# A change to a kernel

A Trainium2 kernel in raw Bass. Each change is traced through the code before it is run; then its result is given, and at the end why.

## The inputs

From the reference program:

~~~python
kernel_name = 'mk_seq_preln_d1_jaxref_r4_7a8758'
~~~

The reference program's inputs, by name, type and shape:

~~~text
L0_attn_x_bld: float32 [2, 2048, 256]
L0_attn_Wq: float32 [256, 16, 64]
L0_attn_Wkv_down: float32 [256, 64]
L0_attn_Wk_up: float32 [64, 16, 64]
L0_attn_Wv_up: float32 [64, 16, 64]
L0_attn_Wout: float32 [16, 64, 256]
L0_ffn_router_W: float32 [2, 256, 6]
L0_ffn_router_b: float32 [2, 6]
L0_ffn_gate_bias: float32 [2, 6]
L0_ffn_exp_Wup: float32 [6, 256, 256]
L0_ffn_exp_bup: float32 [6, 256]
L0_ffn_exp_Wg: float32 [6, 256, 256]
L0_ffn_exp_bg: float32 [6, 256]
L0_ffn_exp_Wdown: float32 [6, 256, 256]
L0_ffn_exp_bdown: float32 [6, 256]
L0_ffn_share_Wup: float32 [256, 512]
L0_ffn_share_bup: float32 [512]
L0_ffn_share_Wg: float32 [256, 256]
L0_ffn_share_bg: float32 [256]
L0_ffn_share_Wdown: float32 [256, 256]
L0_ffn_share_bdown: float32 [256]
L0_ffn_norm_w: float32 [2, 256]
~~~

## The kernel

This version passes the check below. Parts that the changes do not touch are left out, as marked.

~~~python
from contextlib import ExitStack
import numpy as np
import concourse.bass as bass
from concourse import mybir
F32 = mybir.dt.float32
F32R = mybir.dt.float32r
ALU = mybir.AluOpType
ACT = mybir.ActivationFunctionType
AX = mybir.AxisListType
P = 128
B, L, D = 2, 2048, 256
H, HD, LD = 16, 64, 64
E, I = 6, 256
# ... lines 14 to 17 left out
TPB = BLK // P
QB = L // BLK
KT = L // P
PAIRS = H // 2
NBLK = B * QB
# ... lines 23 to 25 left out
DMA = 16
SCORE_STEPS = [(qb, kt) for qb in range(QB) for kt in range(TPB * (qb + 1))]
MAX_STEPS = [(TPB * qb + j, c) for qb in range(QB) for j in range(TPB) for c in range(qb + 1)]
STEPS = len(SCORE_STEPS)
# ... lines 30 to 44 left out
        S = {n: ctx.enter_context(nc.semaphore("w_" + n)) for n in names}
# ... lines 46 to 50 left out
        ps = T["ps"]
# ... lines 52 to 181 left out
        S = {n: ctx.enter_context(nc.semaphore("a_" + n)) for n in names}
# ... lines 183 to 194 left out
        sums = sb("sums", [P, QB, TPB])
# ... lines 196 to 201 left out
        ps, xh, xl, kh, kl, va, vc = (T[k] for k in ("ps", "xt_hi", "xt_lo", "k_hi", "k_lo", "v_hi", "v_lo"))
# ... lines 203 to 287 left out
                def turn(p, more, first=False):
                    for half in range(2):
                        for qb in range(QB):
                            divide(p, half, qb)
                            if half or qb:
                                store(p, half - (qb == 0), (qb - 1) % QB)
                            elif not first:
                                store(p - 1, 1, QB - 1)
                            if more and (half, qb) == (0, 2):
                                stage(p + 2, FIRST_JOBS + NJOBS * p + 8)
# ... lines 298 to 542 left out
                def turn(p, first, last):
                    for s in range(2 * STEPS):
                        if not ON_DVE[s]:
                            make_lo(pool, p, s, first, S["lo_pool"])
                        for n, (_, head, qb) in splits_at(s, last):
                            split_lo(head % 2, qb, FIRST_SPLITS + NSPLITS * p + n,
                                     POOL_LOS * p + los_before(s + 1, False))
# ... lines 550 to 700 left out
        "ps": ctx.enter_context(nc.psum_tensor("ps", [P, 8, BLK], F32)),
# ... lines 702 to 711 left out
        "xt_hi": sb("xt_hi", [P, DT, L], F32R), "xt_lo": sb("xt_lo", [P, DT, L], F32R),
# ... lines 713 to 717 left out
JT = QB * TPB
TILES = (TOP * L - E) // P + E
SLOTS = TILES * P
# ... lines 721 to 726 stand in the diff
# ... lines 727 to 733 left out
                 "counts", "counted", "assign", "slots", "tiles",
# ... lines 735 to 742 left out
        S = {n: ctx.enter_context(nc.semaphore("f_" + n)) for n in names}
        ps, ident = W["ps"], W["ident"]
# ... lines 745 to 751 left out
        xcur, yg, x1t, wk = F["xcur"], F["yg"], F["x1t"], F["wk"]
        staging = xcur[:, 1].rearrange("p q j d -> p (q j d)").rearrange("p (s n) -> p s n", s=2)
        y_raw = yg[:, :].rearrange("p (k n) -> p k n", n=BLK)
        gath = yg[:, :].rearrange("p (k a d) -> p k a d", a=2, d=D)
# ... lines 756 to 762 left out
# ... lines 763 to 769 stand in the diff
# ... lines 770 to 782 left out
        with nc.Block() as block:
            @block.sync
            def _(sp):
# ... lines 786 to 800 left out
                def store_acc(r):
                    sp.wait_ge(S["acc"], 2 * r + 2)
                    sp.dma_start(acc_dram[r], accw[:, :, :]).then_inc(S["acc_stored"], DMA)
# ... lines 804 to 824 left out
                def load_tile(t):
# ... lines 826 to 832 stand in the diff
# ... lines 833 to 835 left out
                def store_tile(t):
                    b, s = t // TILES % 2, t % TILES
                    sp.wait_ge(S["t_out"], t + 1)
                    sp.dma_start(e_slots[b][s * P:(s + 1) * P, :], eo[:, t % 4]).then_inc(S[f"eo_stored{t % 4}"], DMA)
                def load_acc(r):
# ... lines 841 to 847 stand in the diff
                        sp.wait_ge(S["scaled"], TPB * (r - 1))
                    elif r >= 10:
                        sp.wait_ge(S[f"stored{r % 2}"], DMA * TPB * ((r - 10) // 2 + 1))
# ... lines 851 to 856 stand in the diff
                        sp.dma_start(out_v[r - 8][:, j, :], accr[:, r % 2, j, :]).then_inc(S[f"stored{r % 2}"], DMA)
# ... lines 858 to 861 left out
                up, down = stage_parts(1)
# ... lines 863 to 885 left out
                for r in blocks(0):
# ... lines 887 to 896 left out
# ... lines 897 to 910 stand in the diff
# ... lines 911 to 925 left out
# ... lines 926 to 939 stand in the diff
                    sp.wait_ge(S[f"stored{k}"], DMA * TPB * 4)
            @block.tensor
            def _(pe):
                def project(r):
# ... lines 944 to 947 left out
                    for pair in range(PAIRS):
                        pe.wait_ge(S["y_hi"], PAIRS * r + pair + 1)
                        pe.wait_ge(S["y_lo_odd" if pair % 2 else "y_lo_even"], PAIRS // 2 * r + pair // 2 + 1)
                        for j in range(TPB):
                            for n, (a, b) in enumerate(((y_hi, 0), (y_hi, 1), (y_lo, 0))):
                                mm = pe.matmul(ps[:, j // 2, (j % 2) * D:(j % 2 + 1) * D], a[:, pair % 4, j * P:(j + 1) * P],
# ... lines 954 to 965 stand in the diff
                            pe.wait_ge(S["x_norm"], TPB * r + j + 1)
                        else:
                            pe.wait_ge(S["scaled"], TPB * (r - 8) + j + 1)
                        for dt in range(DT):
                            mm = pe.transpose(ps[:, T_BANK + dt, j * P:(j + 1) * P], xcur[:, b, q, j, dt * P:(dt + 1) * P], ident[:, :])
                    mm.then_inc(S["turned"], 1)
                def route(r):
# ... lines 973 to 977 left out
                    for j in range(TPB):
                        terms = [(x, b, dt) for x, b in ((0, 0), (0, 1), (1, 0)) for dt in range(DT)]
                        for n, (x, b, dt) in enumerate(terms):
# ... lines 981 to 989 stand in the diff
                            pe.wait_ge(S["gated"], 4 * r + k - 1)
# ... lines 991 to 1006 left out
                        mm.then_inc(S["up"], 1)
# ... lines 1008 to 1017 stand in the diff
                        pe.wait_ge(S["bias_sum"], r + 2)
                    for m in range(2):
                        pe.wait_ge(S["g_hi"], 2 * r + m + 1)
                        pe.wait_ge(S["g_lo"], 2 * r + m + 1)
                    for j in range(TPB):
                        terms = [(g, b, it) for g, b in ((0, 0), (0, 1), (1, 0)) for it in range(2)]
                        for n, (g, b, it) in enumerate(terms):
                            mm = pe.matmul(ps[:, DOWN_BANK + j // 2, (j % 2) * D:(j % 2 + 1) * D], gg[:, g, it, j * P:(j + 1) * P],
                                           sdn[:, b, it, :], start=n == 0, stop=n == len(terms) - 1)
# ... lines 1027 to 1037 stand in the diff
                    pe.wait_ge(S["small_in"], small_total)
# ... lines 1039 to 1049 left out
                def make_experts(r):
# ... lines 1051 to 1055 left out
                    for k in range(2):
# ... lines 1057 to 1063 left out
                        for it in range(2):
                            mm = pe.matmul(ps[0:E, DOWN_BANK, 0:D], W["exp_up_bias"][:, it, e, :], gate[:, it, :],
                                           start=k == 0 and it == 0, stop=k == 1 and it == 1)
# ... lines 1067 to 1082 stand in the diff
                    if s == 0:
                        pe.wait_ge(S["tiles"], g + 1)
# ... lines 1085 to 1091 stand in the diff
                        mm = pe.transpose(ps[:, TX + t % 2, dt * P:(dt + 1) * P], xg[:, t % 4, dt * P:(dt + 1) * P], ident[:, :])
# ... lines 1093 to 1108 left out
                def turn_gated(t):
                    pe.wait_ge(S["t_g"], t + 1)
                    if t % (2 * TILES) >= 2:
                        pe.wait_ge(S["t_glo"], t - 1)
# ... lines 1113 to 1119 stand in the diff
                def tile_down(t):
                    pe.wait_ge(S["t_ghi"], t + 1)
                    pe.wait_ge(S["t_glo"], t + 1)
# ... lines 1123 to 1137 left out
                def tiles(c):
                    first, end = 2 * TILES * c, 2 * TILES * (c + 1)
                    turn_tile(first)
                    turn_tile(first + 1)
# ... lines 1142 to 1147 stand in the diff
                            turn_gated(t - 1)
# ... lines 1149 to 1165 stand in the diff
                    i = pair // 2
                    act.wait_ge(S[f"y_in{i % 2}"], DMA * (2 * r + i // 2 + 1))
                    if PAIRS * r + pair >= 4:
                        act.wait_ge(S["proj"], PAIRS * r + pair - 3)
# ... lines 1170 to 1175 stand in the diff
                    act.wait_ge(S["up"], 4 * r + k + 1)
                    if r:
                        act.wait_ge(S["g_sum"], 2 * r)
                    act.activation(ss[:, k, :], ps[:, 2 * (k % 2) + 1, :], ACT.Silu,
                                   bias=W["share_b_gate2"][:, k:k + 1]).then_inc(S["silu"], 1)
# ... lines 1181 to 1183 left out
                def g_hi(r):
                    for m in range(2):
                        act.wait_ge(S["g_sum"], 2 * r + m + 1)
                        if r:
                            act.wait_ge(S["down"], 2 * r)
                        act.activation(gg[:, 0, m, :], g0[:, m, :], ACT.Copy).then_inc(S["g_hi"], 1)
# ... lines 1190 to 1216 left out
                def block_of(r):
# ... lines 1218 to 1230 stand in the diff
# ... lines 1231 to 1251 left out
                def tile_out(t):
                    act.wait_ge(S["t_down"], t + 1)
                    if t >= 4:
# ... lines 1255 to 1261 stand in the diff
                        act.wait_ge(S["squared"], u)
                    act.activation(F["junk"][:, :], accr[:, u // 4 % 2, u % 4, :], ACT.Square,
                                   accum_out=F["sums"][:, u // 4 % 2, u % 4:u % 4 + 1]).then_inc(S["squared"], 1)
# ... lines 1265 to 1296 left out
                for r in blocks(1):
                    if 9 <= r < 13:
                        for u in range(16 + 4 * (r - 9), 20 + 4 * (r - 9)):
# ... lines 1300 to 1306 stand in the diff
# ... lines 1307 to 1313 left out
                def g_lo(r):
                    for m in range(2):
                        pool.wait_ge(S["g_hi"], 2 * r + m + 1)
                        pool.tensor_tensor(gg[:, 1, m, :], g0[:, m, :], f32(gg[:, 0, m, :]), ALU.subtract).then_inc(S["g_lo"], 1)
                def scatter(g, n):
                    b, j, k = g % 2, n // 2, n % 2
                    if n == 0:
                        pool.wait_ge(S["slots"], g + 1)
                    if g == 0 and n == 0:
# ... lines 1323 to 1336 stand in the diff
                def rms(r):
                    pool.wait_ge(S["scale_var"], r + 1)
                    if r >= 2:
                        pool.wait_ge(S["scaled"], TPB * (r - 1))
                    pool.tensor_tensor(F["rms"][:, r % 2, :], F["rms_var"][:, :], W["minus_half"][:, :], ALU.pow).then_inc(S["scale"], 1)
                def block_of(r):
# ... lines 1343 to 1346 left out
                    if r + 2 < 8:
# ... lines 1348 to 1358 stand in the diff
                    if g in (0, 2):
                        for k in range((n[q] + n[q + 1]) // 2, n[q + 1]):
                            scatter(g, k)
                    if 8 <= r < 12:
                        for u in range(16 + 4 * (r - 8), 20 + 4 * (r - 8)):
                            gather(u)
                def tiles(c):
# ... lines 1366 to 1376 stand in the diff
                    rms(8 * c + 3)
# ... lines 1378 to 1389 left out
                pool.affine_select(out=W["before"][:, :], in_=W["before"][:, :], compare_op=ALU.is_gt, fill=0.0,
                                   base=0, pattern=[[1, P]], channel_multiplier=-1).then_inc(S["filled"], 1)
# ... lines 1392 to 1399 left out
# ... lines 1400 to 1409 stand in the diff
# ... lines 1410 to 1413 left out
                def residual(r):
                    dve.wait_ge(S[f"x_in{r % 2}"], DMA * (r // 2 + 1))
                    for k in range(2):
                        dve.wait_ge(S["proj"], PAIRS * r + PAIRS)
                        two = x1t[:, r % 2, 2 * k:2 * k + 2, :]
# ... lines 1419 to 1438 left out
                def xt_lo(r):
                    for dt in range(DT):
                        dve.wait_ge(S["xt_hi"], 2 * r + dt + 1)
                        dve.tensor_tensor(xt[:, 1, dt, :], ps[:, T_BANK + dt, :], f32(xt[:, 0, dt, :]), ALU.subtract).then_inc(S["xt_lo"], 1)
# ... lines 1443 to 1460 left out
                    dve.tensor_tensor(eq[:, :, :, :], eq[:, :, :, :], W["earlier"][:, :, :, :], ALU.mult).then_inc(S["route"], 1)
# ... lines 1462 to 1475 left out
                def weigh(r):
                    b, q = part(r)
                    js = slice(TPB * q, TPB * (q + 1))
                    dve.wait_ge(S["tanh"], r + 1)
                    dve.tensor_scalar(F["mix"][:, b, 0, js], F["tanh"][:, :], 0.5, 0.5, ALU.mult, ALU.add).then_inc(S["route"], 1)
# ... lines 1481 to 1524 stand in the diff
                    out = g0[:, k, :] if k < 2 else ss[:, k, :]
                    if k < 2 and r:
                        dve.wait_ge(S["g_lo"], 2 * r - 1 + k)
                    if k == 0 and r == 8:
                        for i in range(4):
                            dve.wait_ge(S[f"eo_stored{i}"], DMA * len([t for t in range(2 * TILES) if t % 4 == i]))
                    dve.scalar_tensor_tensor(out=out, in0=ps[:, 2 * (k % 2), :], scalar=W["share_b_up2"][:, k:k + 1], in1=ss[:, k, :],
                                             op0=ALU.add, op1=ALU.mult).then_inc(S["gated"], 1)
                def add_gated(r, m):
                    dve.wait_ge(S["gated"], 4 * r + 3 + m)
# ... lines 1535 to 1545 stand in the diff
                    up, down = stage_parts(1)
                    dve.wait_ge(S["w_hi"], 1)
                    dve.tensor_tensor(sup[:, 1, 0].rearrange("p n t i -> p (n t i)"), up.rearrange("p n t i -> p (n t i)"),
# ... lines 1549 to 1579 left out
                def bias_lo():
                    dve.wait_ge(S["bias_hi"], 1)
                    dve.tensor_tensor(W["bias"][32:32 + E, :], W["exp_biases"][:, :], f32(W["bias"][0:E, :]), ALU.subtract).then_inc(S["bias_lo"], 1)
# ... lines 1583 to 1592 stand in the diff
                    row = accr[:, u // 4 % 2, u % 4, :]
                    dve.wait_ge(S["add_a"], u + 1)
                    dve.scalar_tensor_tensor(out=row, in0=gath[:, u % 4, 1, :], scalar=F["mix"][:, g % 2, 1, j:j + 1], in1=row,
                                             op0=ALU.mult, op1=ALU.add).then_inc(S["add_b"], 1)
                def variance(r):
                    dve.wait_ge(S["squared"], TPB * (r + 1))
                    if r:
                        dve.wait_ge(S["scale"], r)
                    dve.tensor_scalar(F["rms_var"][:, :], F["sums"][:, r % 2, :], 1.0 / D, RMS_EPS, ALU.mult, ALU.add).then_inc(S["scale_var"], 1)
                def normalize(r):
                    b, q = part(r)
                    c = r // 8
                    dve.wait_ge(S["scale"], r + 1)
                    for j in range(TPB):
                        row = accr[:, r % 2, j, :]
                        out = row if c else xcur[:, b, q, j, :]
                        dve.scalar_tensor_tensor(out=out, in0=row, scalar=F["rms"][:, r % 2, j:j + 1], in1=W["norm_w"][:, c, :],
                                                 op0=ALU.mult, op1=ALU.mult).then_inc(S["scaled"], 1)
                    if c:
                        dve.wait_ge(S[f"x1_in{r % 2}"], DMA * ((r - 8) // 2 + 1))
                        for j in range(TPB):
                            row = accr[:, r % 2, j, :]
                            dve.wait_ge(S["scaled"], TPB * r + j + 1)
                            dve.tensor_tensor(row, row, x1t[:, r % 2, j, :], ALU.add).then_inc(S["out_ready"], 1)
                def block_of(r):
# ... lines 1618 to 1627 left out
# ... lines 1628 to 1643 stand in the diff
# ... lines 1644 to 1646 left out
                    if r == 2:
# ... lines 1648 to 1656 stand in the diff
                    dve.wait_ge(S["t_hi"], t + 1)
                    dve.tensor_tensor(tx[:, t % 2, 1].rearrange("p t n -> p (t n)"), ps[:, TX + t % 2, 0:D],
                                      f32(tx[:, t % 2, 0].rearrange("p t n -> p (t n)")), ALU.subtract).then_inc(S["t_lo"], 1)
# ... lines 1660 to 1663 left out
                    dve.tensor_tensor(eg[:, t % 2, :], ps[:, TU + t % 2, 0:I], es[:, t % 2, :], ALU.mult).then_inc(S["t_g"], 1)
# ... lines 1665 to 1668 left out
                def tiles(c):
# ... lines 1670 to 1672 left out
# ... lines 1673 to 1682 stand in the diff
                            add_second(u)
                            if u % 4 == 0 and u % JT:
# ... lines 1685 to 1714 left out
                xt_lo(8)
# ... lines 1716 to 1727 stand in the diff
# ... lines 1728 to 1733 left out
def build_mixture(nc, W, w, y_dram, out):
# ... lines 1735 to 1737 left out
    x1_dram = nc.dram_tensor("x1_kept", [NBLK, P, TPB, D], F32).ap()
    with ExitStack() as ctx:
        def sb(name, shape, dt=F32):
            return ctx.enter_context(nc.sbuf_tensor(name, shape, dt))
        W = dict(W)
# ... lines 1743 to 1752 left out
        W["earlier"] = sb("earlier", [P, TPB, E, E])
        W["before"], W["all"] = sb("before", [P, P]), sb("all", [P, P])
        W["count"], W["steps"], W["own"] = sb("count", [P, TILES]), sb("steps", [P, JT]), sb("own", [P, 1])
        F = {"yy": sb("yy", [P, 2, 4, BLK], F32R), "xt": sb("xt", [P, 2, DT, BLK], F32R), "gg": sb("gg", [P, 2, 2, BLK], F32R),
             "pick": sb("pick", [P, 2, TILES], F32R),
             "xcur": sb("xcur", [P, 2, QB, TPB, D]), "yg": sb("yg", [P, 4 * BLK]), "x1t": sb("x1t", [P, 2, TPB, D]),
# ... lines 1759 to 1761 left out
             "sums": sb("sums_sq", [P, 2, TPB]), "rms": sb("rms", [P, 2, TPB]), "rms_var": sb("rms_var", [P, TPB]),
# ... lines 1763 to 1765 left out
             "first": sb("first", [P, 2, JT, E]), "second": sb("second", [P, 2, JT, E]), "chosen": sb("chosen", [P, 2, JT, E]),
             "mix": sb("mix", [P, 2, 2, JT]), "ranks": sb("ranks", [P, 2, JT * E]),
             "run0": sb("run0", [P, 24, E]), "run1": sb("run1", [P, 24, E]),
             "large": sb("large", [P, E, JT]), "ntile": sb("ntile", [P, E]), "lower": sb("lower", [P, E, E]),
             "base_t": sb("base_t", [P, E]), "base_s": sb("base_s", [P, E]), "place": sb("place", [P, JT, E]),
             "picked": sb("picked", [P, JT, E]), "slot_f": sb("slot_f", [P, 2, JT]), "slot_i": sb("slot_i", [P, 2, 2, JT], I32),
             "over": sb("over", [P, TILES, E - 1]), "tile_f": sb("tile_f", [P, TILES]), "tile_i": sb("tile_i", [P, 2, TILES], I32),
# ... lines 1773 to 1828 left out
~~~

## The check

Each version is built for the chip and then run in the instruction-level simulator with its race detector on. The run must end, and the outputs must be finite and agree with the reference within bounds. A version can fail by a data race, a semaphore race, a deadlock, NaN or inf, wrong values, a read of memory that it has not written, or a refusal by the build. The simulator fills memory that was never written with NaN and refuses most reads of bytes that still belong to an earlier tile. The race detector takes semaphore waits and drains, with what follows from them, as order. Queue order serves between TensorE's matmuls and transposes, except in the row-tile case below; on another engine it does not order a compute instruction's write after an earlier compute instruction's read, whatever the distance. It also counts as data races, when nothing orders them, two engines on one PSUM bank and 32-partition quadrant, reads included; two matmuls from different row tiles of one tiling mode into one bank and quadrant; and two Pool instructions in which different Q7 cores both read or both write the same 16 partitions, the cores being counted from each operand's start partition. A wait on an engine's compute instruction covers its earlier compute instructions. Most reads of SBUF or PSUM bytes last written under another tensor's name are refused, padding included.

## Change 1, to the kernel above

~~~diff
--- before.py
+++ after.py
@@ -721,6 +721,7 @@
 PREP = ["share_up", "share_gate0", "share_gate1", "share_down"] + [f"{k}{e}" for e in range(E) for k in ("up", "gate")] + [
     f"down{e}" for e in range(E)]
 SPLIT = {name: n + 1 for n, name in enumerate(PREP)}
+LATE = (14, 15)
 def build_tokens(nc, W, F, w, x_v, out_v, y_v, x_slots, e_slots, acc_dram, x1_dram):
     with ExitStack() as ctx:
         names = ["small_in", "stage0", "stage1", "filled", "zeroed", "cleared",
@@ -763,7 +764,7 @@
         xt, gg, accw, accr = F["xt"], F["gg"], F["accw"], F["accr"]
         sup, sdn, wu = W["sup"], W["sdn"], W["wu"]
         full = slice(None)
-        T_BANK, DOWN_BANK = 6, 4
+        T_BANK, DOWN_BANK, COUNT_BANK = 6, 4, 2
         TU, TX, TG, TD = 0, 2, 4, 6
         small = ["router_b", "gate_bias", "norm_w", "exp_biases", "exp_up_bias", "share_b_down", "share_b_up", "share_b_gate"]
         small_total = DMA * (len(small) + ROUNDS)
@@ -826,7 +827,7 @@
                     if t % TILES == 0:
                         sp.wait_ge(S[f"scattered{t // TILES}"], DMA * 2 * JT)
                     if t % (2 * TILES) == 0:
-                        last = 8 * (t // (2 * TILES)) + 8
+                        last = LATE[0] if t else 8
                         sp.wait_ge(S["gated"], 4 * last)
                         sp.wait_ge(S["g_sum"], 2 * last)
                     if t >= 4:
@@ -841,7 +842,7 @@
                     if r == 0:
                         sp.wait_ge(S["acc_stored"], DMA * 8)
                     elif r == 8:
-                        sp.wait_ge(S["acc_stored"], DMA * 16)
+                        sp.wait_ge(S["acc_stored"], DMA * LATE[0])
                         sp.wait_ge(S["x1_stored0"], DMA * 4)
                         sp.wait_ge(S["x1_stored1"], DMA * 4)
                     if 2 <= r < 10:
@@ -851,6 +852,9 @@
                     sp.dma_start(accr[:, r % 2], acc_dram[r]).then_inc(S[f"acc_in{r % 2}"], DMA)
                     if r >= 8:
                         sp.dma_start(x1t[:, r % 2], x1_dram[r - 8]).then_inc(S[f"x1_in{r % 2}"], DMA)
+                def load_x1(r):
+                    sp.wait_ge(S[f"stored{r % 2}"], DMA * TPB * ((r - 10) // 2 + 1))
+                    sp.dma_start(x1t[:, r % 2], x1_dram[r - 8]).then_inc(S[f"x1_in{r % 2}"], DMA)
                 def store_out(r):
                     for j in range(TPB):
                         sp.wait_ge(S["out_ready"], TPB * (r - 8) + j + 1)
@@ -897,14 +901,17 @@
                     if r in (0, 1):
                         load_expert(2 * r + 2)
                         load_expert(2 * r + 3)
+                    if r:
+                        store_acc(r - 1)
                     if r == 6:
                         for e in range(E):
                             load_down(e)
-                    store_acc(r)
                 def tiles(c):
                     first = 2 * TILES * c
                     for t in range(first, first + 3):
                         load_tile(t)
+                    if c == 0:
+                        store_acc(7)
                     for t in range(first, first + 2 * TILES):
                         if t + 3 < first + 2 * TILES:
                             load_tile(t + 3)
@@ -926,14 +933,15 @@
                 for r in blocks(1):
                     if r < 12:
                         load_acc(r - 4)
-                    store_acc(r)
+                    if r - 1 in range(8, 14):
+                        store_acc(r - 1)
                 tiles(1)
                 load_acc(12)
                 load_acc(13)
                 store_out(12)
-                load_acc(14)
+                load_x1(14)
                 store_out(13)
-                load_acc(15)
+                load_x1(15)
                 store_out(14)
                 store_out(15)
                 for k in range(2):
@@ -954,12 +962,14 @@
                                                nn[:, b, pair, :], start=pair == 0 and n == 0 and j % 2 == 0,
                                                stop=pair == PAIRS - 1 and n == 2, skip_group_check=True)
                         mm.then_inc(S["proj"], 1)
-                def turn(r):
+                def turn(r, n):
                     if r == 8:
                         pe.wait_ge(S["t_out"], 2 * TILES)
-                    elif r:
-                        pe.wait_ge(S["logits"], r)
-                        pe.wait_ge(S["xt_lo"], 2 * r)
+                    elif n == 16:
+                        pe.wait_ge(S["t_out"], 4 * TILES)
+                    elif n:
+                        pe.wait_ge(S["logits"], min(n, 16))
+                        pe.wait_ge(S["xt_lo"], 2 * n)
                     b, q = part(r)
                     for j in range(TPB):
                         if r < 8:
@@ -981,9 +991,18 @@
                             mm = pe.matmul(ps[:, T_BANK, j * 8:j * 8 + E], xt[:, x, dt, j * P:(j + 1) * P],
                                            W["router"][:, b, c, dt, :], start=n == 0, stop=n == len(terms) - 1)
                     mm.then_inc(S["routed"], 1)
-                def shared_up(r):
-                    for k in range(4):
+                def shared_up(r, ks):
+                    for k in ks:
                         n, m = k // 2, k % 2
+                        if r in LATE and k == 0:
+                            pe.wait_ge(S["xt_hi"], 2 * r + 6)
+                            pe.wait_ge(S["xt_lo"], 2 * r + 6)
+                        if r == LATE[0] and k == 0:
+                            pe.wait_ge(S["t_g"], 4 * TILES)
+                        if r == LATE[0] and k == 1:
+                            pe.wait_ge(S["t_lo"], 4 * TILES)
+                        if k == 1 and r and r % QB == 0:
+                            pe.wait_ge(S["counted"], r // QB)
                         if k >= 2:
                             pe.wait_ge(S["gated"], 4 * r + k - 1)
                         elif r:
@@ -1008,10 +1027,10 @@
                 def shared_down(r):
                     if r == 8:
                         pe.wait_ge(S["t_glo"], 2 * TILES)
+                    elif r == LATE[0]:
+                        pe.wait_ge(S["t_glo"], 4 * TILES)
                     elif r:
                         pe.wait_ge(S["acc"], 2 * r)
-                    if r % QB == QB - 1:
-                        pe.wait_ge(S["counted"], r // QB + 1)
                     if r == 0:
                         pe.wait_ge(S["share_bias"], 1)
                     if r < 3:
@@ -1027,11 +1046,11 @@
                         if j % 2:
                             mm.then_inc(S["down"], 1)
                 def count(g):
-                    pe.wait_ge(S["acc"], 2 * (QB * g + QB - 1))
+                    pe.wait_ge(S["gated"], 4 * min(QB * g + QB, LATE[0]))
                     pe.wait_ge(S["route"], ROUTE_STEPS * (QB * g + QB - 1) + 9)
                     mask = F["chosen"][:, g % 2].rearrange("p j e -> p (j e)")
-                    pe.matmul(ps[:, DOWN_BANK, 0:JT * E], W["before"][:, :], mask, start=True, stop=True)
-                    pe.matmul(ps[:, DOWN_BANK, JT * E:2 * JT * E], W["all"][:, :], mask, start=True, stop=True).then_inc(S["counts"], 1)
+                    pe.matmul(ps[:, COUNT_BANK, 0:JT * E], W["before"][:, :], mask, start=True, stop=True)
+                    pe.matmul(ps[:, COUNT_BANK, JT * E:2 * JT * E], W["all"][:, :], mask, start=True, stop=True).then_inc(S["counts"], 1)
                 def make_shared():
                     up_t, gate = stage_parts(0)
                     pe.wait_ge(S["stage0"], 2 * DMA)
@@ -1067,16 +1086,22 @@
                         mm.then_inc(S["made"], 1)
                 def block_of(r):
                     route(r)
-                    shared_up(r)
+                    if r not in LATE:
+                        shared_up(r, range(3))
+                    if r == LATE[0]:
+                        shared_down(r - 1)
                     if (r + 1) % 8:
-                        turn(r + 1)
+                        turn(r + 1, r + 1)
+                    if r not in LATE:
+                        shared_up(r, (3,))
+                        if r % 8:
+                            shared_down(r - 1)
                     if r + 2 < 8:
                         project(r + 2)
                     if r < 3:
                         make_experts(r)
                     if r % QB == QB - 1:
                         count(r // QB)
-                    shared_down(r)
                 expert = {}
                 def turn_tile(t):
                     g, s = t // TILES, t % TILES
@@ -1085,7 +1110,9 @@
                     if t >= 2:
                         pe.wait_ge(S["t_lo"], t - 1)
                     if t == 2 * TILES:
-                        pe.wait_ge(S["gated"], 4 * 16)
+                        pe.wait_ge(S["gated"], 4 * LATE[0])
+                    if t % (2 * TILES) == 0:
+                        pe.wait_ge(S["counted"], t // TILES + 2)
                     expert[t] = pe.value_load(F["tile_i"][0:1, g % 2, s:s + 1], min_val=0, max_val=E - 1)
                     pe.wait_ge(S[f"xg_in{t % 4}"], DMA * (t // 4 + 1))
                     for dt in range(DT):
@@ -1113,7 +1140,7 @@
                     elif t < 2:
                         pe.wait_ge(S["acc"], 2 * 8)
                     else:
-                        pe.wait_ge(S["acc"], 2 * 16)
+                        pe.wait_ge(S["acc"], 2 * LATE[0])
                     for it in range(2):
                         mm = pe.transpose(ps[:, TG + t % 2, it * P:(it + 1) * P], eg[:, t % 2, it * P:(it + 1) * P], ident[:, :])
                     mm.then_inc(S["t_turned"], 1)
@@ -1142,6 +1169,8 @@
                     for t in range(first, end + 2):
                         if t < end:
                             tile_up(t)
+                        if t == 0:
+                            shared_down(7)
                         if t - 2 >= first:
                             tile_down(t - 2)
                         if first <= t - 1 < end:
@@ -1149,17 +1178,25 @@
                         if t + 2 < end:
                             turn_tile(t + 2)
                 project(0)
-                turn(0)
+                turn(0, 0)
                 make_shared()
                 project(1)
                 for r in blocks(0):
                     block_of(r)
                 pe.wait_ge(S["bias_lo"], 1)
                 tiles(0)
-                turn(8)
+                turn(8, 8)
                 for r in blocks(1):
                     block_of(r)
                 tiles(1)
+                turn(14, 16)
+                shared_up(14, range(3))
+                turn(15, 17)
+                shared_up(14, (3,))
+                shared_up(15, (0, 1))
+                shared_down(14)
+                shared_up(15, (2, 3))
+                shared_down(15)
             @block.scalar
             def _(act):
                 def split_y(r, pair):
@@ -1170,6 +1207,12 @@
                     act.activation(y_hi[:, pair % 4, :], y_raw[:, pair % 4, :], ACT.Copy).then_inc(S["y_hi"], 1)
                 def xt_hi(r):
                     act.wait_ge(S["turned"], r + 1)
+                    if r == 17:
+                        act.wait_ge(S["up"], 4 * 15)
+                    elif r < 15:
+                        act.wait_ge(S["up"], 4 * r)
+                    else:
+                        act.wait_ge(S["routed"], r)
                     for dt in range(DT):
                         act.activation(xt[:, 0, dt, :], ps[:, T_BANK + dt, :], ACT.Copy).then_inc(S["xt_hi"], 1)
                 def silu(r, k):
@@ -1218,13 +1261,16 @@
                     if r + 2 < 8:
                         for pair in range(4):
                             split_y(r + 2, pair)
-                    silu(r, 0)
+                    if r not in LATE:
+                        silu(r, 0)
                     tanh(r)
-                    for k in range(1, 4):
-                        silu(r, k)
-                    g_hi(r)
+                    if r not in LATE:
+                        for k in range(1, 4):
+                            silu(r, k)
                     if (r + 1) % 8:
                         xt_hi(r + 1)
+                    if r not in LATE:
+                        g_hi(r)
                     if r + 2 < 8:
                         for pair in range(4, PAIRS):
                             split_y(r + 2, pair)
@@ -1255,7 +1301,10 @@
                         act.wait_ge(S[f"eo_stored{t % 4}"], DMA * (t // 4))
                     act.activation(eo[:, t % 4, :], ps[:, TD + t % 2, 0:D], ACT.Copy).then_inc(S["t_out"], 1)
                 def square(u):
-                    act.wait_ge(S["add_b"], u + 1)
+                    if u // TPB in LATE:
+                        act.wait_ge(S["acc"], u // 2 + 1)
+                    else:
+                        act.wait_ge(S["add_b"], u + 1)
                     if u >= 8:
                         act.wait_ge(S["scale_var"], u // TPB - 1)
                     if u:
@@ -1300,7 +1349,23 @@
                             square(u)
                     block_of(r)
                 tiles(1)
-                for u in range(48, 64):
+                xt_hi(16)
+                silu(14, 0)
+                silu(14, 1)
+                silu(14, 2)
+                silu(14, 3)
+                xt_hi(17)
+                for u in range(48, 52):
+                    square(u)
+                silu(15, 0)
+                silu(15, 1)
+                g_hi(14)
+                for u in range(52, 56):
+                    square(u)
+                silu(15, 2)
+                silu(15, 3)
+                g_hi(15)
+                for u in range(56, 64):
                     square(u)
             @block.gpsimd
             def _(pool):
@@ -1323,14 +1388,14 @@
                         pool.wait_ge(S["cleared"], 2 * DMA)
                     pool.indirect_dma_start(out=x_slots[b], out_offset=bass.IndirectOffsetOnAxis(F["slot_i"][:, b, k, j:j + 1], axis=0),
                                             in_=xcur[:, b, j // TPB, j % TPB, :], in_offset=None).then_inc(S[f"scattered{g}"], DMA)
-                def gather(u):
+                def gather(u, ks=(0, 1)):
                     g, j = u // JT, u % JT
-                    if j == 0:
+                    if j == 0 and 0 in ks:
                         for k in range(4):
                             pool.wait_ge(S[f"eo_stored{k}"], DMA * len([t for t in range(TILES * (g + 1)) if t % 4 == k]))
                     if u >= 4:
                         pool.wait_ge(S["add_b"], u - 3)
-                    for k in range(2):
+                    for k in ks:
                         pool.indirect_dma_start(out=gath[:, u % 4, k, :], out_offset=None, in_=e_slots[g % 2],
                                                 in_offset=bass.IndirectOffsetOnAxis(F["slot_i"][:, g % 2, k, j:j + 1], axis=0)
                                                 ).then_inc(S[f"gathered{u % 4}"], DMA)
@@ -1348,11 +1413,12 @@
                         y_lo_odd(r + 2, 1)
                         y_lo_odd(r + 2, 3)
                     g, q = r // QB - 1, r % QB
-                    n = [0, 8, 20, 32, 32]
+                    n = [0, 8, 20, 32, 32] if r < 8 else [0, 14, 26, 32, 32]
                     if g in (0, 2):
                         for k in range(n[q], (n[q] + n[q + 1]) // 2):
                             scatter(g, k)
-                    g_lo(r)
+                    if r not in LATE:
+                        g_lo(r)
                     if r + 2 < 8:
                         y_lo_odd(r + 2, 5)
                         y_lo_odd(r + 2, 7)
@@ -1366,11 +1432,14 @@
                     first = 2 * TILES * c
                     for t in range(first, first + 2 * TILES):
                         i = t - first
-                        if 2 <= i < 34:
-                            scatter(2 * c + 1, i - 2)
-                        k = i - TILES
-                        if k >= 2 and k % 2 == 0 and (k - 2) // 2 < JT:
-                            gather(32 * c + (k - 2) // 2)
+                        for n in range(2 * JT):
+                            if 5 + n - n // 6 == i:
+                                pool.wait_ge(S["t_up"], t)
+                                scatter(2 * c + 1, n)
+                        k = i - TILES - 2
+                        if 0 <= k < 2 * JT:
+                            pool.wait_ge(S["t_up"], t)
+                            gather(32 * c + k // 2, (k % 2,))
                         r = norm_at(t + 1, c)
                         if r is not None:
                             rms(r)
@@ -1400,10 +1469,19 @@
                 for r in blocks(1):
                     block_of(r)
                 tiles(1)
-                for u in range(48, 64):
+                for u in range(48, 54):
                     gather(u)
-                    if u % 4 == 3 and u >= 55:
-                        rms(u // 4 - 1)
+                rms(12)
+                g_lo(14)
+                for u in range(54, 58):
+                    gather(u)
+                rms(13)
+                for u in range(58, 60):
+                    gather(u)
+                g_lo(15)
+                for u in range(60, 64):
+                    gather(u)
+                rms(14)
                 rms(15)
             @block.vector
             def _(dve):
@@ -1481,44 +1559,49 @@
                     dve.tensor_scalar(F["mix"][:, b, 1, js], F["tanh"][:, :], -0.5, 0.5, ALU.mult, ALU.add).then_inc(S["route"], 1)
                 def take_counts(g):
                     dve.wait_ge(S["counts"], g + 1)
-                    dve.tensor_copy(F["ranks"][:, :, :].rearrange("p a n -> p (a n)"), ps[:, DOWN_BANK, 0:2 * JT * E]).then_inc(S["counted"], 1)
-                def assign(g):
-                    b = g % 2
-                    base = ASSIGN_STEPS * g
-                    def done(ins, n):
-                        ins.then_inc(S["assign"], 1)
-                        dve.wait_ge(S["assign"], base + n)
+                    dve.tensor_copy(F["ranks"][:, :, :].rearrange("p a n -> p (a n)"), ps[:, COUNT_BANK, 0:2 * JT * E]).then_inc(S["counted"], 1)
+                def assigned(g, n, ins):
+                    ins.then_inc(S["assign"], 1)
+                    dve.wait_ge(S["assign"], ASSIGN_STEPS * g + n)
+                def total_before(g):
                     runs = [F["run0"], F["run1"]]
-                    local = F["ranks"][:, 0, :].rearrange("p (j e) -> p j e", e=E)
                     total = F["ranks"][:, 1, :].rearrange("p (j e) -> p j e", e=E)
                     dve.wait_ge(S["counted"], g + 1)
-                    done(dve.tensor_copy(runs[0][:, 8:24, :], total), 1)
+                    assigned(g, 1, dve.tensor_copy(runs[0][:, 8:24, :], total))
                     for n, k in enumerate((1, 2, 4, 8)):
                         old, new = runs[n % 2], runs[(n + 1) % 2]
-                        done(dve.tensor_tensor(new[:, 8:24, :], old[:, 8:24, :], old[:, 8 - k:24 - k, :], ALU.add), 2 + n)
-                    sums = runs[0]
-                    large, ntile, base_t = F["large"], F["ntile"], F["base_t"]
-                    done(dve.tensor_scalar(W["steps"][:, 0:JT], W["count"][:, 0:JT], float(P), None, ALU.mult), 6)
-                    done(dve.tensor_tensor(large[:, :, :], sums[:, 23, :, None].broadcast_to([P, E, JT]),
-                                           W["steps"][:, None, 0:JT].broadcast_to([P, E, JT]), ALU.is_gt), 7)
-                    done(dve.tensor_reduce(ntile[:, :], large[:, :, :], AX.X, ALU.add), 8)
-                    done(dve.tensor_tensor(F["lower"][:, :, :], W["earlier"][:, 0, :, :], ntile[:, None, :].broadcast_to([P, E, E]), ALU.mult), 9)
-                    done(dve.tensor_reduce(base_t[:, :], F["lower"][:, :, :], AX.X, ALU.add), 10)
+                        assigned(g, 2 + n, dve.tensor_tensor(new[:, 8:24, :], old[:, 8:24, :], old[:, 8 - k:24 - k, :], ALU.add))
+                def first_tiles(g):
+                    large, ntile = F["large"], F["ntile"]
+                    assigned(g, 6, dve.tensor_scalar(W["steps"][:, 0:JT], W["count"][:, 0:JT], float(P), None, ALU.mult))
+                    assigned(g, 7, dve.tensor_tensor(large[:, :, :], F["run0"][:, 23, :, None].broadcast_to([P, E, JT]),
+                                                     W["steps"][:, None, 0:JT].broadcast_to([P, E, JT]), ALU.is_gt))
+                    assigned(g, 8, dve.tensor_reduce(ntile[:, :], large[:, :, :], AX.X, ALU.add))
+                    assigned(g, 9, dve.tensor_tensor(F["lower"][:, :, :], W["earlier"][:, 0, :, :],
+                                                     ntile[:, None, :].broadcast_to([P, E, E]), ALU.mult))
+                    assigned(g, 10, dve.tensor_reduce(F["base_t"][:, :], F["lower"][:, :, :], AX.X, ALU.add))
+                def places(g):
                     place = F["place"]
-                    done(dve.tensor_tensor(place[:, :, :], sums[:, 8:24, :], total, ALU.subtract), 11)
-                    done(dve.tensor_tensor(place[:, :, :], place[:, :, :], local, ALU.add), 12)
-                    done(dve.tensor_scalar(F["base_s"][:, :], base_t[:, :], float(P), None, ALU.mult), 13)
-                    done(dve.tensor_tensor(place[:, :, :], place[:, :, :], F["base_s"][:, None, :].broadcast_to([P, JT, E]), ALU.add), 14)
+                    local, total = (F["ranks"][:, a, :].rearrange("p (j e) -> p j e", e=E) for a in range(2))
+                    assigned(g, 11, dve.tensor_tensor(place[:, :, :], F["run0"][:, 8:24, :], total, ALU.subtract))
+                    assigned(g, 12, dve.tensor_tensor(place[:, :, :], place[:, :, :], local, ALU.add))
+                    assigned(g, 13, dve.tensor_scalar(F["base_s"][:, :], F["base_t"][:, :], float(P), None, ALU.mult))
+                    assigned(g, 14, dve.tensor_tensor(place[:, :, :], place[:, :, :],
+                                                      F["base_s"][:, None, :].broadcast_to([P, JT, E]), ALU.add))
+                def slots(g):
+                    b = g % 2
                     for k, mask in enumerate((F["first"], F["second"])):
-                        done(dve.tensor_tensor(F["picked"][:, :, :], place[:, :, :], mask[:, b], ALU.mult), 15 + 2 * k)
-                        done(dve.tensor_reduce(F["slot_f"][:, k, :], F["picked"][:, :, :], AX.X, ALU.add), 16 + 2 * k)
+                        assigned(g, 15 + 2 * k, dve.tensor_tensor(F["picked"][:, :, :], F["place"][:, :, :], mask[:, b], ALU.mult))
+                        assigned(g, 16 + 2 * k, dve.tensor_reduce(F["slot_f"][:, k, :], F["picked"][:, :, :], AX.X, ALU.add))
                     if g >= 2:
                         dve.wait_ge(S["scaled"], JT * (g - 1))
                     dve.tensor_copy(F["slot_i"][:, b], F["slot_f"][:, :, :]).then_inc(S["slots"], 1)
-                    done(dve.tensor_tensor(F["over"][:, :, :], W["count"][:, 0:TILES, None].broadcast_to([P, TILES, E - 1]),
-                                           base_t[:, None, 1:E].broadcast_to([P, TILES, E - 1]), ALU.is_ge), 19)
-                    done(dve.tensor_reduce(F["tile_f"][:, :], F["over"][:, :, :], AX.X, ALU.add), 20)
-                    done(dve.tensor_copy(F["tile_i"][:, b, :], F["tile_f"][:, :]), 21)
+                def tile_experts(g):
+                    b = g % 2
+                    assigned(g, 19, dve.tensor_tensor(F["over"][:, :, :], W["count"][:, 0:TILES, None].broadcast_to([P, TILES, E - 1]),
+                                                      F["base_t"][:, None, 1:E].broadcast_to([P, TILES, E - 1]), ALU.is_ge))
+                    assigned(g, 20, dve.tensor_reduce(F["tile_f"][:, :], F["over"][:, :, :], AX.X, ALU.add))
+                    assigned(g, 21, dve.tensor_copy(F["tile_i"][:, b, :], F["tile_f"][:, :]))
                     dve.tensor_scalar(F["pick"][:, b, :], F["tile_f"][:, :], W["own"][:, :], None, ALU.is_equal).then_inc(S["tiles"], 1)
                 def gated(r, k):
                     dve.wait_ge(S["silu"], 4 * r + k + 1)
@@ -1535,11 +1618,17 @@
                     dve.tensor_tensor(g0[:, m, :], g0[:, m, :], ss[:, 2 + m, :], ALU.add).then_inc(S["g_sum"], 1)
                 def take_shared(r):
                     b, q = part(r)
-                    if r:
+                    if r in LATE:
+                        dve.wait_ge(S["add_b"], TPB * (r + 1))
+                    elif r:
                         dve.wait_ge(S["acc_stored"], DMA * r)
                     for k in range(2):
                         dve.wait_ge(S["down"], 2 * r + k + 1)
                         js = slice(2 * k, 2 * k + 2)
+                        if r in LATE:
+                            two = accr[:, r % 2, js, :]
+                            dve.tensor_tensor(two, ps[:, DOWN_BANK + k, :].rearrange("p (j d) -> p j d", d=D), two, ALU.add).then_inc(S["acc"], 1)
+                            continue
                         dve.tensor_tensor(accw[:, js, :], ps[:, DOWN_BANK + k, :].rearrange("p (j d) -> p j d", d=D),
                                           xcur[:, b, q, js, :], ALU.add).then_inc(S["acc"], 1)
                 def split_shared():
@@ -1583,10 +1672,14 @@
                 def add_first(u):
                     g, j = u // JT, u % JT
                     row = accr[:, u // 4 % 2, u % 4, :]
-                    if u % 4 == 0:
+                    late = u // TPB in LATE
+                    if late and u % 4 == 0:
+                        dve.wait_ge(S[f"stored{u // 4 % 2}"], DMA * TPB * (u // 8 - 4))
+                    elif u % 4 == 0:
                         dve.wait_ge(S[f"acc_in{u // 4 % 2}"], DMA * (u // 8 + 1))
+                    base = xcur[:, 1, j // TPB, j % TPB, :] if late else row
                     dve.wait_ge(S[f"gathered{u % 4}"], 2 * DMA * (u // 4 + 1))
-                    dve.scalar_tensor_tensor(out=row, in0=gath[:, u % 4, 0, :], scalar=F["mix"][:, g % 2, 0, j:j + 1], in1=row,
+                    dve.scalar_tensor_tensor(out=row, in0=gath[:, u % 4, 0, :], scalar=F["mix"][:, g % 2, 0, j:j + 1], in1=base,
                                              op0=ALU.mult, op1=ALU.add).then_inc(S["add_a"], 1)
                 def add_second(u):
                     g, j = u // JT, u % JT
@@ -1628,16 +1721,21 @@
                     if r + 2 < 8:
                         y_lo_even(r + 2, 0)
                         y_lo_even(r + 2, 2)
-                    gated(r, 0)
+                    if r not in LATE:
+                        gated(r, 0)
                     weigh(r)
                     if 9 <= r < 13:
                         normalize(r - 5)
-                    for k in range(1, 4):
-                        gated(r, k)
-                    for m in range(2):
-                        add_gated(r, m)
+                    if r not in LATE:
+                        for k in range(1, 4):
+                            gated(r, k)
                     if (r + 1) % 8:
                         xt_lo(r + 1)
+                    if 1 <= r % 8 and r - 1 not in LATE:
+                        take_shared(r - 1)
+                    if r not in LATE:
+                        for m in range(2):
+                            add_gated(r, m)
                     if r + 2 < 8:
                         y_lo_even(r + 2, 4)
                         y_lo_even(r + 2, 6)
@@ -1648,9 +1746,12 @@
                         bias_lo()
                     if r % QB == QB - 1:
                         take_counts(r // QB)
-                    take_shared(r)
-                    if r % QB == QB - 1:
-                        assign(r // QB)
+                    if r % 8 == QB - 1:
+                        total_before(r // QB)
+                        first_tiles(r // QB)
+                        places(r // QB)
+                        slots(r // QB)
+                        tile_experts(r // QB)
                     if r == 6:
                         split_down()
                 def tile_lo(t):
@@ -1673,10 +1774,22 @@
                     for t in range(first, end + 1):
                         if t < end:
                             tile_gated(t)
+                        if t == 0:
+                            take_shared(7)
                         if first <= t - 1:
                             tile_glo(t - 1)
                         if t + 2 < end:
                             tile_lo(t + 2)
+                        if t == first:
+                            total_before(2 * c + 1)
+                        if t == first + 1:
+                            first_tiles(2 * c + 1)
+                        if t == first + 2:
+                            places(2 * c + 1)
+                        if t == first + 3:
+                            slots(2 * c + 1)
+                        if t == first + 4:
+                            tile_experts(2 * c + 1)
                         u = unit_at(t, c)
                         if u is not None:
                             add_first(u)
@@ -1716,12 +1829,43 @@
                 for r in blocks(1):
                     block_of(r)
                 tiles(1)
-                for r in range(12, 16):
-                    for u in range(4 * r, 4 * r + 4):
-                        add_first(u)
-                        add_second(u)
-                    variance(r)
-                    normalize(r)
+                xt_lo(16)
+                for k in range(4):
+                    gated(14, k)
+                xt_lo(17)
+                for m in range(2):
+                    add_gated(14, m)
+                for u in range(48, 52):
+                    add_first(u)
+                    add_second(u)
+                gated(15, 0)
+                gated(15, 1)
+                variance(12)
+                gated(15, 2)
+                gated(15, 3)
+                for m in range(2):
+                    add_gated(15, m)
+                for u in range(52, 56):
+                    add_first(u)
+                    add_second(u)
+                normalize(12)
+                variance(13)
+                for u in range(56, 58):
+                    add_first(u)
+                    add_second(u)
+                normalize(13)
+                for u in range(58, 60):
+                    add_first(u)
+                    add_second(u)
+                take_shared(14)
+                variance(14)
+                for u in range(60, 64):
+                    add_first(u)
+                    add_second(u)
+                take_shared(15)
+                normalize(14)
+                variance(15)
+                normalize(15)
         clear_semaphores(nc, S.values())
 FILLS = 6 + TILES + 2
 ROUTE_STEPS, ASSIGN_STEPS = 13, 21
~~~

### Trace

1. Hunks in order.
- `LATE = (14, 15)` and `COUNT_BANK = 2` are new.
- SP: `load_tile` waits for `gated`/`g_sum` of 14 blocks in round 1, `load_acc(8)` waits for `acc_stored` 14, `load_x1` is added, and `store_acc` moves one block later and stops at 13.
- PE: `turn(r, n)` takes an ordinal, `shared_up(r, ks)` is split, `shared_down` runs one block late, and `count` moves to bank 2. A tail runs shared blocks 14 and 15 after `tiles(1)`.
- ACT: `xt_hi` gains waits on `up`/`routed`, `square` takes `acc` for late rows, and the tail mixes silu, `g_hi` and squares.
- Pool: `gather` gains `ks`, scatter and gather are paced by `t_up`, and the tail is gather 48..53, rms(12), g_lo(14), and so on.
- DVE: `assign` is cut into five parts, `take_shared` is late and writes `accr` for 14 and 15, and the tail interleaves `gated`, adds, `variance` and `normalize`.

2. Is bank 2 free for `count`? `count(0)` runs in block 3 and waits `gated` 4*min(4,14)=16, so the DVE has read bank 2 for all four k. `count(3)` runs in block 15 and waits `gated` 56, which is every block up to 13. Blocks 14 and 15 do no `shared_up` in place. The next writer is held by `counted`: `k == 1 and r % QB == 0` waits `r // QB`, and `turn_tile` at t=0 waits `counted` 2 and at t=2*TILES waits 4. The bank is ordered.

3. Does the late `shared_down` for block 7 hold together? In `tiles(0)` PE runs `tile_up(0)` in TU banks 0 and 1, then `shared_down(7)` in banks 4 and 5. `turn_gated(0)` is issued later and waits `acc` 16, which `take_shared(7)` supplies after `tile_gated(0)` on DVE. `tile_gated(0)` needs only the tile's up result and its silu, not `acc`. No cycle shows here.

4. `acc_stored` counts. `store_acc` is issued for 0..6 in blocks 1..7, for 7 in `tiles(0)`, and for 8..13 in blocks 9..14. The total is 14, matching `DMA * LATE[0]`. `take_shared(13)` runs in block 14, since `1 <= r % 8 and r - 1 not in LATE`, and gives `acc` 28, which `turn_gated` of round 1 waits for. These counts agree.

5. Ordinals of the xt chain. Blocks 0..15 give `turned` 16, `xt_hi` 32 and `xt_lo` 32. `turn(14, 16)` makes `turned` 17. `xt_hi(16)` waits 17 and `routed` 16, and `xt_lo(16)` brings `xt_lo` to 34. `shared_up(14)` waits 2*14+6=34 on both. `turn(15, 17)` waits `xt_lo` 34, and `xt_hi(17)` waits `up` 60, which is blocks 0..13 plus all four k of block 14. On PE the fourth, `shared_up(14, (3,))`, follows `turn(15, 17)` with nothing in between that needs `xt_hi(17)`. This closes.

6. Late rows in `accr`. `add_first(56)` waits `stored0` for 56//8-4=3 stores of four rows: blocks 8, 10 and 12. For 60 it is `stored1` with 9, 11 and 13. `load_x1(14)` waits (14-10)//2+1=3 of the same, and `normalize(14)` waits `x1_in0` 4, met by loads 8, 10, 12 and 14. `store_out(12)` depends on `normalize(12)`, which DVE issues before u=56. The rows close by count.

7. The tail across engines, in program order.
DVE: xt_lo(16), gated(14,0..3), xt_lo(17), add_gated(14,·), adds 48..51, **gated(15,0)**, gated(15,1), **variance(12)**, gated(15,2), and on.
Pool: gather 48..53, **rms(12)**, **g_lo(14)**, gather 54..57, rms(13), and on.
ACT: xt_hi(16), silu(14,0..3), xt_hi(17), square 48..51, silu(15,0), silu(15,1), g_hi(14), and on.

8. What does gated(15,0) wait for? `silu` 61, and then, because `k < 2 and r`, `dve.wait_ge(S["g_lo"], 2 * r - 1 + k)`, which is 29. `g_lo` gets two increments per block. Blocks 0..13 give 28, and Pool's `block_of` skips 14 and 15 with `if r not in LATE: g_lo(r)`. The 29th increment can only be m=0 of g_lo(14) in the tail.

9. Can Pool reach g_lo(14)? The gathers before it pass: gather(52) and gather(53) wait `add_b` 49 and 50, and DVE issues adds 48..51 before gated(15,0). Next comes rms(12), whose first line is `pool.wait_ge(S["scale_var"], r + 1)`, a wait for 13. `scale_var` gets one increment per `variance(r)`, so 13 is variance(12). That call sits in the DVE tail after gated(15,0) and gated(15,1).

10. Could variance(12) have been counted earlier? It waits `squared` 52, and squares 48..51 run only in ACT's tail, needing `add_b` 49..52 from DVE's tail. Gather, rms and normalize for block 12 also belong to the tail in both versions. So at gated(15,0) `scale_var` is at most 12.

11. The circle is therefore: DVE at gated(15,0) needs `g_lo` 29; Pool's g_lo(14) stands behind rms(12); rms(12) needs `scale_var` 13; variance(12) stands behind gated(15,0) on DVE. Each engine runs one instruction stream, and a wait holds what follows it. ACT does not break it: it can finish square 51, silu(15,0), silu(15,1) and even g_hi(14), but neither semaphore is raised by ACT.

12. Remaining places, briefly. The five parts of `assign` keep steps 1..21 with a wait after each, so `run0`, `place` and `base_t` stay ordered. `square` for u=56 waits `acc` 29, which take_shared(14) supplies after adds 56..59. take_shared(14) waits `add_b` 60 before it rewrites `accr`. Its operands are one PSUM and one SBUF tensor on VectorE, which is legal. The scatter and gather pacing in `tiles` rests partly on omitted lines (`TOP`, `unit_at`), so it is not settled here.

13. Weighing. Steps 8 to 11 give a cycle in printed lines, independent of timing and data. Nothing traced before it shows a race, though the paced gathers and the reshuffled block order leave some room for an earlier report. The forecast is that the run stops in the tail with DVE, Pool and those behind them waiting.

Verdict before the run: it deadlocks (chance of passing: 2 in 100).

### Result

The version failed with a data race.

~~~text
RaceCondition: Single-core race (core 0)
WRITE(work) without proper synchronization with prior op READ(work) that updates f_eo_stored0 to 592, but this WRITE only waited on f_eo_stored0 >= 576. The prior op is SDMA packets on HWDGE queue of SP (qSPDynamicHW) engines 0,1,2,3,4,5,6,7,8,9,10,11,12,13,14,15 (#979 on engine 0).
Prior Instruction I-12851 :  SP DMACopy wait:S[f_t_out]>=145 out=[dt.float32@e_slots1_set+1081344:[[256, 128], [1, 256]]] in=[dt.float32@work_set+2048:[[3072, 128], [1, 256]]] queue=qSPDynamicHW mode=Copy oob_is_err=True cce_op=AluOpType.bypass single_packet=False ant_dge_precooked=True  update:S[f_eo_stored0]+=16
Current Instruction I-33834 : DVE TensorScalarPtr wait:S[f_g_lo]>=27 out=[dt.float32@work_set+2048:[[3072, 128], [1, 512]]] in=[dt.float32@ps_set:[[4096, 128], [1, 512]], dt.float32@share_b_up2_set:[[4, 128], [1, 1]], dt.float32@work_set:[[3072, 128], [1, 512]]] op0=AluOpType.add reverse0=False op1=AluOpType.mult reverse1=False apply_transpose=False is_tensor_scalar_addr=False is_scalar_tensor_tensor=True is_tensor_tensor_scan=False negate_second_output=False  update:S[f_gated]++1
~~~

## Trying a fix

`gated(14, 0)` (`f_g_lo` >= 27) writes `g0` in `work` at 2048, the bytes the DMA of tile 144 (`f_t_out` >= 145) still reads as `eo` slot 0. That store raises `f_eo_stored0` to 37*16 = 592; DVE knows only 576, likely through `tile_out`. `gated` waits for the `eo` stores only at `r == 8`. Moving block 14 behind `tiles(1)` set this off: it needs the waits for all 4 * TILES stores, at its first write of `g0`.
Two circles lie behind it. Steps 8 to 11 hold: `g_lo(14)` must precede `rms(12)`. ACT's `square(52)` needs `add_b` 53, whose add follows `gated(15, 2)`, which needs `silu` 63 from behind that square; `silu(15, 2)` and `silu(15, 3)` must go first.

~~~diff
--- before.py
+++ after.py
@@ -1361,8 +1361,8 @@
                 silu(15, 1)
                 g_hi(14)
+                silu(15, 2)
+                silu(15, 3)
                 for u in range(52, 56):
                     square(u)
-                silu(15, 2)
-                silu(15, 3)
                 g_hi(15)
                 for u in range(56, 64):
@@ -1472,6 +1472,6 @@
                 for u in range(48, 54):
                     gather(u)
+                g_lo(14)
                 rms(12)
-                g_lo(14)
                 for u in range(54, 58):
                     gather(u)
@@ -1609,7 +1609,7 @@
                     if k < 2 and r:
                         dve.wait_ge(S["g_lo"], 2 * r - 1 + k)
-                    if k == 0 and r == 8:
+                    if k == 0 and r in (8, LATE[0]):
                         for i in range(4):
-                            dve.wait_ge(S[f"eo_stored{i}"], DMA * len([t for t in range(2 * TILES) if t % 4 == i]))
+                            dve.wait_ge(S[f"eo_stored{i}"], DMA * len([t for t in range((2 if r == 8 else 4) * TILES) if t % 4 == i]))
                     dve.scalar_tensor_tensor(out=out, in0=ps[:, 2 * (k % 2), :], scalar=W["share_b_up2"][:, k:k + 1], in1=ss[:, k, :],
                                              op0=ALU.add, op1=ALU.mult).then_inc(S["gated"], 1)
~~~

All four `eo_stored` counts become 592 before block 14 writes `g0`, and those stores need nothing from the tail. `g_lo(14)` then needs only `g_hi(14)`, and `silu(15, 2)` only `up` 63 and `g_sum` 30, so both circles open. Retracing the remaining tail finds every wait supplied by an earlier instruction. The risk is another aliased tensor or an omitted wait, since the run stopped at the start of the tail. Chance of passing: 80 in 100.

The patched version passed the check.

The race is gone and the whole tail runs to the end with agreeing outputs, though not on a chip. The patch cures it, and by the printed lines opens both circles; no hunk was run alone. "`g_lo(14)` then needs only `g_hi(14)`" leaves out gathers 48..53, which still precede it on Pool. The layout of `work` is in left-out lines: the message reports the overlap for slot 0 alone, and the wait on all four slots follows the printed guard at block 8. Given up: `gated(14, 0)` no longer overlaps the last `eo` stores, and squares 52..55 follow `silu(15, 3)`.

## Why change 1 failed

The deciding rule is in the Trainium skill's page "DMA: Bandwidth & Descriptors": only the full semaphore increment shows that a DMA is done. PE's `t_out` wait for `4 * TILES` shows that ACT wrote `eo`, not that the DMA has read it. Before the change, blocks 14 and 15 ran ahead of `tiles(1)`, and the guard at block 8 covered the first round. A chip has the same hazard: a late store could send shared-block values into `e_slots`.

The trace in hindsight. Step 7 lists gated(14,0..3), but step 8 goes straight to gated(15,0). No step asked what `g0` overlays when its writer moves past `tiles(1)`, so step 13's "Nothing traced before it shows a race" rested on a gap. The printed guard with `range(2 * TILES)` was the clue.

The cycle of steps 8 to 11 recounts correctly, but it lies later in the DVE tail than the reported write, and it was not run. The error was in ranking it as met first. The trace also missed a second cycle, past the point where ACT's list in step 7 breaks off with "and on": ACT's squares 52..55 stood before `silu(15, 2)`, while DVE adds 52..55 after `gated(15, 2)`. The patched version reorders both places.

Step 2 is wrong in one bank detail and step 3 is not borne out in another, both without effect on the result. Step 2 says that the DVE reads bank 2 for all four k, but `gated` reads `ps[:, 2 * (k % 2), :]`, so bank 2 serves k = 1 and 3; the wait for `gated` 16 covers both. Step 3 puts `tile_up(0)` in banks 0 and 1, but the printed instruction that raises `t_g` reads a tile's up result at `TU + t % 2`, which is bank 0 for tile 0; the lines that place the gate half are left out.

To carry over. When a block of work moves across a phase that reuses its scratch bytes, find each guard tied to the old crossing (here `r == 8`) and check that the new crossing is also ordered after the last uses of those bytes; for a compute write after the read of a DMA that SP issued, as here, that means that DMA's full completion count, through a wait of its own or one that it follows from. A wait on the instruction that filled the buffer does not cover them.
